# Layer-norm statistics moved to accumulator outputs on the Vector and Scalar engines, four W_up staging slots, and reordered down-projection passes and parameter loads

A Trainium2 kernel in raw Bass, reviewed for correctness before it was run.

## The reference

~~~python
import numpy as np
import jax
import jax.numpy as jnp
def _softmax(x, axis=-1):
    return jax.nn.softmax(x, axis=axis)
def _gelu(x):
    return jax.nn.gelu(x, approximate=True)
def _silu(x):
    return jax.nn.silu(x)
def _sigmoid(x):
    return jax.nn.sigmoid(x)
def _layernorm(x, axis=-1, eps=1e-05):
    m = jnp.mean(x, axis=axis, keepdims=True)
    v = jnp.var(x, axis=axis, keepdims=True)
    return (x - m) / jnp.sqrt(v + eps)
def _scatter_add(tgt, idx, src, axis=0):
    return tgt.at[idx].add(src)
def _segment_sum(src, seg, n):
    return jax.ops.segment_sum(src, seg, n)
kernel_name = 'mk_cond_seq_d1_seqx_r2_b93546'
def setup_inputs(seed: int=0):
    np.random.seed(seed)
    _w = jnp.asarray
    def _rec_inputs():
        import jax
        import jax.numpy as jnp
        _rk = jax.random.key(seed)
        x = -1.528e-05 + 0.9999 * jax.random.normal(jax.random.fold_in(_rk, 1), (8, 512, 1024), jnp.float32)
        _lenS = 512 - jax.random.randint(jax.random.fold_in(_rk, 7), (8,), 0, max(1, 512 // 4) + 1, jnp.int32)
        _lenS2 = 512 - jax.random.randint(jax.random.fold_in(_rk, 8), (8,), 0, max(1, 512 // 4) + 1, jnp.int32)
        itok_B_1_2 = jax.random.randint(jax.random.fold_in(_rk, 11), (8,), 1, 3, jnp.int32)
        return (x, itok_B_1_2)
    x, itok_B_1_2 = _rec_inputs()
    def _L0_cond_setup():
        import jax, jax.numpy as jnp
        import numpy as np
        H = 1024
        K = 512
        R = 3
        B = 8
        S = 1024
        LN_EPS = 1e-05
        key = jax.random.key(seed)
        ks = jax.random.split(key, 8)
        sd_d = 1.0 / np.sqrt(H)
        sd_u = 1.0 / np.sqrt(K)
        return {'role': jax.random.randint(ks[0], (B,), 0, R), 'hidden_states': jax.random.normal(ks[1], (B, S, H), dtype=jnp.float32), 'W_down': jax.random.uniform(ks[2], (R, H, K), jnp.float32, -sd_d, sd_d), 'b_down': jax.random.uniform(ks[3], (R, K), jnp.float32, -sd_d, sd_d), 'W_up': jax.random.uniform(ks[4], (R, K, H), jnp.float32, -sd_u, sd_u), 'b_up': jax.random.uniform(ks[5], (R, H), jnp.float32, -sd_u, sd_u), 'gamma': jnp.ones((R, H), jnp.float32), 'beta': jnp.zeros((R, H), jnp.float32)}
    _L0_cond_all = _L0_cond_setup()
    _L0_cond_in = {k: v for k, v in _L0_cond_all.items() if k in ('W_down', 'b_down', 'W_up', 'b_up', 'gamma', 'beta')}
    del _L0_cond_all
    return {'x': x, 'itok_B_1_2': itok_B_1_2, 'L0_cond_W_down': _L0_cond_in['W_down'], 'L0_cond_b_down': _L0_cond_in['b_down'], 'L0_cond_W_up': _L0_cond_in['W_up'], 'L0_cond_b_up': _L0_cond_in['b_up'], 'L0_cond_gamma': _L0_cond_in['gamma'], 'L0_cond_beta': _L0_cond_in['beta']}
def reference(x, itok_B_1_2, L0_cond_W_down, L0_cond_b_down, L0_cond_W_up, L0_cond_b_up, L0_cond_gamma, L0_cond_beta):
    import jax
    import jax.numpy as jnp
    def _L0_cond_ref(role, hidden_states, W_down, b_down, W_up, b_up, gamma, beta):
        import jax, jax.numpy as jnp
        import numpy as np
        H = 1024
        K = 512
        R = 3
        B = 8
        S = 1024
        LN_EPS = 1e-05
        h = jnp.einsum('bsh,bhk->bsk', hidden_states, W_down[role]) + b_down[role][:, None, :]
        h = jax.nn.gelu(h, approximate=False)
        u = jnp.einsum('bsk,bkh->bsh', h, W_up[role]) + b_up[role][:, None, :]
        y = hidden_states + u
        mean = jnp.mean(y, axis=-1, keepdims=True)
        var = jnp.mean(jnp.square(y - mean), axis=-1, keepdims=True)
        yn = (y - mean) * jax.lax.rsqrt(var + LN_EPS)
        return yn * gamma[role][:, None, :] + beta[role][:, None, :]
    x = _L0_cond_ref(itok_B_1_2, x, L0_cond_W_down, L0_cond_b_down, L0_cond_W_up, L0_cond_b_up, L0_cond_gamma, L0_cond_beta)
    return x
_drawn_inputs = setup_inputs
def setup_inputs(seed=0):
    import zlib
    import numpy as np
    out = dict(_drawn_inputs(seed))
    spreads = {'L0_cond_gamma': (1.0, 0.2), 'L0_cond_beta': (0.0, 0.1)}
    factors = {'L0_cond_b_down': 8.0}
    for name, (base, spread) in spreads.items():
        noise = np.random.default_rng([zlib.crc32(name.encode()), seed]).standard_normal(out[name].shape)
        drawn = base * np.exp(spread * noise) if base else spread * noise
        out[name] = jnp.asarray(drawn.astype(out[name].dtype))
    for name, factor in factors.items():
        out[name] = (out[name] * factor).astype(out[name].dtype)
    return out
~~~

## The kernel before

This version passed the check below.

~~~python
from contextlib import ExitStack
import concourse.bass as bass
from concourse import mybir
P = 128
LN_EPS = 1e-05
ALU = mybir.AluOpType
ACT = mybir.ActivationFunctionType
F32 = mybir.dt.float32
F32R = mybir.dt.float32r
I32 = mybir.dt.int32
def bass_role_adapter_layernorm(
    nc: bass.Bass,
    x: bass.AP,
    xT: bass.AP,
    roles: bass.AP,
    W_down: bass.AP,
    b_down_cols: bass.AP,
    W_up: bass.AP,
    b_up: bass.AP,
    gamma: bass.AP,
    beta: bass.AP,
    out: bass.AP,
):
    B, S, H = x.shape
    R, _, K = W_down.shape
    HC = H // P
    KC = K // P
    NT = S // P
    NLOAD = 4
    CPL = HC // NLOAD
    BANK = 512
    HALVES = H // BANK
    NSTAGE = 2
    assert KC == NLOAD and S == BANK and K == BANK and HALVES == 2 and NT == 4
    with ExitStack() as ctx:
        def sb(name, shape, dt):
            return ctx.enter_context(nc.sbuf_tensor(name, shape, dt))
        def sem(name):
            return ctx.enter_context(nc.semaphore(name))
        x_stage = sb("x_stage", [P, NSTAGE, CPL * S], F32)
        wd_stage = sb("wd_stage", [P, NSTAGE, CPL * K], F32)
        wu_stage = sb("wu_stage", [P, NSTAGE, H], F32)
        x_hi = sb("x_hi", [P, NLOAD, CPL * S], F32R)
        x_lo = sb("x_lo", [P, NLOAD, CPL * S], F32R)
        wd_hi = sb("wd_hi", [P, NLOAD, CPL * K], F32R)
        wd_lo = sb("wd_lo", [P, NLOAD, CPL * K], F32R)
        wu_hi = sb("wu_hi", [P, KC, H], F32R)
        wu_lo = sb("wu_lo", [P, KC, H], F32R)
        h_full = sb("h_full", [P, KC, S], F32)
        h_hi = sb("h_hi", [P, KC, S], F32R)
        h_lo = sb("h_lo", [P, KC, S], F32R)
        rows = sb("rows", [P, NT, H], F32)
        b_up_all = sb("b_up_all", [P, R * H], F32)
        gamma_all = sb("gamma_all", [P, R * H], F32)
        beta_all = sb("beta_all", [P, R * H], F32)
        b_down_all = sb("b_down_all", [P, R * KC], F32)
        roles_sb = sb("roles_sb", [1, B], I32)
        bn_parts = sb("bn_parts", [P, NT, HALVES, 6], F32)
        mean_var = sb("mean_var", [P, NT, 2], F32)
        var_eps = sb("var_eps", [P, NT], F32)
        rstd = sb("rstd", [P, NT], F32)
        eps = sb("eps", [P, 1], F32)
        minus_half = sb("minus_half", [P, 1], F32)
        down_ps = ctx.enter_context(nc.psum_tensor("down_ps", [P, KC, BANK], F32))
        up_ps = ctx.enter_context(nc.psum_tensor("up_ps", [P, 2, H], F32))
        roles_landed = sem("roles_landed")
        b_down_landed = sem("b_down_landed")
        b_up_landed = sem("b_up_landed")
        gamma_landed = sem("gamma_landed")
        beta_landed = sem("beta_landed")
        x_landed = [sem(f"x_landed{i}") for i in range(NSTAGE)]
        wd_landed = [sem(f"wd_landed{i}") for i in range(NSTAGE)]
        wu_landed = [sem(f"wu_landed{i}") for i in range(NSTAGE)]
        rows_landed = [sem(f"rows_landed{t}") for t in range(NT)]
        stored = [sem(f"stored{t}") for t in range(NT)]
        x_hi_ready = sem("x_hi_ready")
        wd_hi_ready = sem("wd_hi_ready")
        wu_hi_ready = sem("wu_hi_ready")
        h_full_ready = sem("h_full_ready")
        h_hi_ready = sem("h_hi_ready")
        x_split = sem("x_split")
        wd_split = sem("wd_split")
        wu_split = sem("wu_split")
        h_split = sem("h_split")
        d_part_used = sem("d_part_used")
        down_ready = sem("down_ready")
        up_ready = sem("up_ready")
        biased = sem("biased")
        summed = sem("summed")
        bn_ready = sem("bn_ready")
        mean_ready = sem("mean_ready")
        constants_ready = sem("constants_ready")
        var_eps_ready = sem("var_eps_ready")
        rstd_ready = sem("rstd_ready")
        scaled = sem("scaled")
        normed = sem("normed")
        def landed(batch, i):
            return 16 * ((NLOAD // NSTAGE) * batch + i // NSTAGE + 1)
        def load_role(eng, batch):
            return eng.value_load(roles_sb[0:1, bass.ds(batch, 1)], min_val=0, max_val=R - 1)
        def is_first(batch):
            return isinstance(batch, int) and batch == 0
        def is_last(batch):
            return isinstance(batch, int) and batch == B - 1
        block = ctx.enter_context(nc.Block())
        @block.sync
        def _(sp):
            def load_x_part(batch, i):
                sp.dma_start(x_stage[:, i % NSTAGE, :],
                             xT[batch].rearrange("(p n c) s -> p n (c s)", n=NLOAD, c=CPL)[:, i, :]
                             ).then_inc(x_landed[i % NSTAGE], 16)
            def load_wd_part(role, i):
                sp.dma_start(wd_stage[:, i % NSTAGE, :],
                             W_down[role].rearrange("(p n c) k -> p n (c k)", n=NLOAD, c=CPL)[:, i, :]
                             ).then_inc(wd_landed[i % NSTAGE], 16)
            def load_wu_part(role, i):
                sp.dma_start(wu_stage[:, i % NSTAGE, :],
                             W_up[role, i * P:(i + 1) * P, :]).then_inc(wu_landed[i % NSTAGE], 16)
            def load_rows(batch, t):
                sp.dma_start(rows[:, t, :], x[batch, t * P:(t + 1) * P, :]).then_inc(rows_landed[t], 16)
            def steps(b):
                first, last = is_first(b), is_last(b)
                role = load_role(sp, b)
                for i in range(NSTAGE, NLOAD):
                    sp.wait_ge(wu_split, KC * b + i - NSTAGE + 1)
                    load_wu_part(role, i)
                if not last:
                    next_role = load_role(sp, b + 1)
                    for i in range(NSTAGE):
                        sp.wait_ge(x_split, NLOAD * b + NLOAD - NSTAGE + i + 1)
                        load_x_part(b + 1, i)
                        sp.wait_ge(wd_split, NLOAD * b + NLOAD - NSTAGE + i + 1)
                        load_wd_part(next_role, i)
                for t in range(NT):
                    if not first:
                        sp.wait_ge(stored[t], 16 * b)
                    load_rows(b, t)
                if not last:
                    for i in range(NSTAGE, NLOAD):
                        sp.wait_ge(x_split, NLOAD * (b + 1) + i - NSTAGE + 1)
                        load_x_part(b + 1, i)
                        sp.wait_ge(wd_split, NLOAD * (b + 1) + i - NSTAGE + 1)
                        load_wd_part(next_role, i)
                    for i in range(NSTAGE):
                        sp.wait_ge(wu_split, KC * b + KC - NSTAGE + i + 1)
                        load_wu_part(next_role, i)
                for t in range(NT):
                    sp.wait_ge(normed, NT * b + t + 1)
                    sp.dma_start(out[b, t * P:(t + 1) * P, :], rows[:, t, :]).then_inc(stored[t], 16)
            sp.dma_start(roles_sb[:, :], roles).then_inc(roles_landed, 16)
            load_x_part(0, 0)
            sp.wait_ge(roles_landed, 16)
            first_role = load_role(sp, 0)
            load_wd_part(first_role, 0)
            load_x_part(0, 1)
            load_wd_part(first_role, 1)
            for i in range(NSTAGE, NLOAD):
                sp.wait_ge(x_split, i - NSTAGE + 1)
                load_x_part(0, i)
                sp.wait_ge(wd_split, i - NSTAGE + 1)
                load_wd_part(first_role, i)
            for i in range(NSTAGE):
                load_wu_part(first_role, i)
            sp.dma_start(b_down_all[:, :], b_down_cols).then_inc(b_down_landed, 16)
            for all_roles, param, param_landed in ((b_up_all, b_up, b_up_landed),
                                                   (gamma_all, gamma, gamma_landed),
                                                   (beta_all, beta, beta_landed)):
                row = param.rearrange("(a r) h -> a (r h)", a=1)
                sp.dma_start(all_roles[:, :], row.to_broadcast((P, R * H))).then_inc(param_landed, 16)
            steps(0)
            with sp.Fori(1, B - 1) as b:
                steps(b)
            steps(B - 1)
            for t in range(NT):
                sp.wait_ge(stored[t], 16 * B)
        @block.tensor
        def _(pe):
            def down(batch, n, c, kc, first, last):
                ks = slice(c * K + kc * P, c * K + (kc + 1) * P)
                ss = slice(c * S, (c + 1) * S)
                bank = down_ps[:, kc, :]
                pe.matmul(bank, wd_hi[:, n, ks], x_hi[:, n, ss], start=first, stop=False)
                pe.matmul(bank, wd_hi[:, n, ks], x_lo[:, n, ss], start=False, stop=False)
                return pe.matmul(bank, wd_lo[:, n, ks], x_hi[:, n, ss], start=False, stop=last)
            def up(t, kc):
                ts = slice(t * P, (t + 1) * P)
                half = [slice(i * BANK, (i + 1) * BANK) for i in range(HALVES)]
                for i in range(HALVES):
                    pe.matmul(up_ps[:, t % 2, half[i]], h_hi[:, kc, ts], wu_hi[:, kc, half[i]],
                              start=(kc == 0), stop=False)
                for i in range(HALVES):
                    pe.matmul(up_ps[:, t % 2, half[i]], h_hi[:, kc, ts], wu_lo[:, kc, half[i]],
                              start=False, stop=False)
                for i in range(HALVES):
                    mm = pe.matmul(up_ps[:, t % 2, half[i]], h_lo[:, kc, ts], wu_hi[:, kc, half[i]],
                                   start=False, stop=(kc == KC - 1))
                return mm
            def steps(b):
                first = is_first(b)
                if not first:
                    pe.wait_ge(h_split, KC * b)
                for n in range(NLOAD // 2):
                    pe.wait_ge(x_split, NLOAD * b + n + 1)
                    pe.wait_ge(wd_split, NLOAD * b + n + 1)
                    for kc in range(KC):
                        for c in range(CPL):
                            mm = down(b, n, c, kc, first=(n == 0 and c == 0), last=False)
                    mm.then_inc(d_part_used, 1)
                pe.wait_ge(x_split, NLOAD * (b + 1))
                pe.wait_ge(wd_split, NLOAD * (b + 1))
                for kc in range(KC):
                    for n in range(NLOAD // 2, NLOAD):
                        for c in range(CPL):
                            mm = down(b, n, c, kc, first=False, last=(n == NLOAD - 1 and c == CPL - 1))
                    mm.then_inc(down_ready, 1)
                for t in range(NT):
                    if t < 2:
                        if not first:
                            pe.wait_ge(summed, NT * b)
                    else:
                        pe.wait_ge(summed, NT * b + t - 1)
                    for kc in range(KC):
                        if t == 0:
                            pe.wait_ge(wu_split, KC * b + kc + 1)
                            pe.wait_ge(h_split, KC * b + kc + 1)
                        mm = up(t, kc)
                    mm.then_inc(up_ready, 1)
            steps(0)
            with pe.Fori(1, B - 1) as b:
                steps(b)
            steps(B - 1)
        @block.scalar
        def _(act):
            def round_x_part(batch, i):
                act.wait_ge(x_landed[i % NSTAGE], landed(batch, i))
                act.copy(x_hi[:, i, :], x_stage[:, i % NSTAGE, :]).then_inc(x_hi_ready, 1)
            def round_wd_part(batch, i):
                act.wait_ge(wd_landed[i % NSTAGE], landed(batch, i))
                act.copy(wd_hi[:, i, :], wd_stage[:, i % NSTAGE, :]).then_inc(wd_hi_ready, 1)
            def round_next_part(b, i):
                if i < NLOAD // 2:
                    act.wait_ge(d_part_used, (NLOAD // 2) * b + i + 1)
                else:
                    act.wait_ge(down_ready, KC * (b + 1))
                round_x_part(b + 1, i)
                round_wd_part(b + 1, i)
            def steps(b):
                first, last = is_first(b), is_last(b)
                role = load_role(act, b)
                if not first:
                    act.wait_ge(up_ready, NT * b)
                for i in range(KC):
                    act.wait_ge(wu_landed[i % NSTAGE], landed(b, i))
                    act.copy(wu_hi[:, i, :], wu_stage[:, i % NSTAGE, :]).then_inc(wu_hi_ready, 1)
                for kc in range(KC):
                    if not last and kc < NLOAD // 2:
                        round_next_part(b, kc)
                    act.wait_ge(down_ready, KC * b + kc + 1)
                    if not first:
                        act.wait_ge(h_split, KC * b)
                    bias = b_down_all[:, bass.ds(role * KC + kc, 1)]
                    act.activation(h_full[:, kc, :], down_ps[:, kc, :], ACT.Gelu,
                                   bias=bias).then_inc(h_full_ready, 1)
                    act.wait_ge(h_full_ready, KC * b + kc + 1)
                    act.copy(h_hi[:, kc, :], h_full[:, kc, :]).then_inc(h_hi_ready, 1)
                if not last:
                    for i in range(NLOAD // 2, NLOAD):
                        round_next_part(b, i)
            act.wait_ge(roles_landed, 16)
            for i in range(NLOAD):
                round_x_part(0, i)
                round_wd_part(0, i)
            act.wait_ge(b_down_landed, 16)
            steps(0)
            with act.Fori(1, B - 1) as b:
                steps(b)
            steps(B - 1)
        @block.gpsimd
        def _(pool):
            def steps(b):
                role = load_role(pool, b)
                for t in range(NT):
                    pool.wait_ge(b_up_landed, 16)
                    pool.wait_ge(rows_landed[t], 16 * (b + 1))
                    pool.tensor_tensor(rows[:, t, :], rows[:, t, :], b_up_all[:, bass.ds(role * H, H)],
                                       ALU.add).then_inc(biased, 1)
                for t in range(NT):
                    pool.wait_ge(mean_ready, NT * b + t + 1)
                    pool.tensor_tensor(var_eps[:, t:t + 1], mean_var[:, t, 1:2], eps[:, :],
                                       ALU.add).then_inc(var_eps_ready, 1)
                    pool.wait_ge(var_eps_ready, NT * b + t + 1)
                    pool.tensor_tensor(rstd[:, t:t + 1], var_eps[:, t:t + 1], minus_half[:, :],
                                       ALU.pow).then_inc(rstd_ready, 1)
            pool.memset(eps[:, :], LN_EPS).then_inc(constants_ready, 1)
            pool.memset(minus_half[:, :], -0.5).then_inc(constants_ready, 1)
            pool.wait_ge(constants_ready, 2)
            pool.wait_ge(roles_landed, 16)
            steps(0)
            with pool.Fori(1, B - 1) as b:
                steps(b)
            steps(B - 1)
        @block.vector
        def _(dve):
            def split_x_part(batch, i):
                dve.wait_ge(x_hi_ready, NLOAD * batch + i + 1)
                dve.tensor_tensor(x_lo[:, i, :], x_stage[:, i % NSTAGE, :], x_hi[:, i, :].bitcast(F32),
                                  ALU.subtract).then_inc(x_split, 1)
            def split_wd_part(batch, i):
                dve.wait_ge(wd_hi_ready, NLOAD * batch + i + 1)
                dve.tensor_tensor(wd_lo[:, i, :], wd_stage[:, i % NSTAGE, :], wd_hi[:, i, :].bitcast(F32),
                                  ALU.subtract).then_inc(wd_split, 1)
            def split_next_part(b, i):
                split_x_part(b + 1, i)
                split_wd_part(b + 1, i)
            def sum_tile(b, t):
                dve.wait_ge(biased, NT * b + t + 1)
                dve.wait_ge(up_ready, NT * b + t + 1)
                dve.tensor_tensor(rows[:, t, :], up_ps[:, t % 2, :], rows[:, t, :],
                                  ALU.add).then_inc(summed, 1)
            def norm_tile(b, t, role):
                tiles = NT * b + t + 1
                dve.wait_ge(summed, tiles)
                for i in range(HALVES):
                    stats = dve.bn_stats(bn_parts[:, t, i, :], rows[:, t, i * BANK:(i + 1) * BANK])
                stats.then_inc(bn_ready, 1)
                dve.wait_ge(gamma_landed, 16)
                dve.wait_ge(beta_landed, 16)
                dve.wait_ge(bn_ready, tiles)
                dve.bn_aggr(mean_var[:, t, :], bn_parts[:, t, :, :]).then_inc(mean_ready, 1)
                dve.wait_ge(mean_ready, tiles)
                dve.scalar_tensor_tensor(out=rows[:, t, :], in0=rows[:, t, :], scalar=mean_var[:, t, 0:1],
                                         in1=gamma_all[:, bass.ds(role * H, H)],
                                         op0=ALU.subtract, op1=ALU.mult).then_inc(scaled, 1)
                dve.wait_ge(rstd_ready, tiles)
                dve.wait_ge(scaled, tiles)
                dve.scalar_tensor_tensor(out=rows[:, t, :], in0=rows[:, t, :], scalar=rstd[:, t:t + 1],
                                         in1=beta_all[:, bass.ds(role * H, H)],
                                         op0=ALU.mult, op1=ALU.add).then_inc(normed, 1)
            def steps(b):
                first, last = is_first(b), is_last(b)
                role = load_role(dve, b)
                for i in range(KC):
                    dve.wait_ge(wu_hi_ready, KC * b + i + 1)
                    dve.tensor_tensor(wu_lo[:, i, :], wu_stage[:, i % NSTAGE, :], wu_hi[:, i, :].bitcast(F32),
                                      ALU.subtract).then_inc(wu_split, 1)
                for kc in range(KC):
                    if not last and kc < NLOAD // 2:
                        split_next_part(b, kc)
                    dve.wait_ge(h_hi_ready, KC * b + kc + 1)
                    dve.tensor_tensor(h_lo[:, kc, :], h_full[:, kc, :], h_hi[:, kc, :].bitcast(F32),
                                      ALU.subtract).then_inc(h_split, 1)
                for t in range(NT):
                    if not last and t < NLOAD // 2:
                        split_next_part(b, NLOAD // 2 + t)
                    sum_tile(b, t)
                    norm_tile(b, t, role)
            dve.wait_ge(roles_landed, 16)
            for i in range(NLOAD):
                split_x_part(0, i)
                split_wd_part(0, i)
            steps(0)
            with dve.Fori(1, B - 1) as b:
                steps(b)
            steps(B - 1)
def kernel(**inputs):
    import numpy as np
    import concourse.bacc as bacc
    from concourse.bass_utils import run_bass_kernel_spmd
    x = np.ascontiguousarray(inputs["x"])
    roles = np.ascontiguousarray(inputs["itok_B_1_2"])
    b_down = np.ascontiguousarray(inputs["L0_cond_b_down"])
    R, K = b_down.shape
    arrays = {
        "x": x,
        "xT": np.ascontiguousarray(x.transpose(0, 2, 1)),
        "roles": roles.reshape(1, -1),
        "W_down": np.ascontiguousarray(inputs["L0_cond_W_down"]),
        "b_down_cols": np.ascontiguousarray(b_down.reshape(R, K // P, P).transpose(2, 0, 1).reshape(P, -1)),
        "W_up": np.ascontiguousarray(inputs["L0_cond_W_up"]),
        "b_up": np.ascontiguousarray(inputs["L0_cond_b_up"]),
        "gamma": np.ascontiguousarray(inputs["L0_cond_gamma"]),
        "beta": np.ascontiguousarray(inputs["L0_cond_beta"]),
    }
    nc = bacc.Bacc("TRN2", target_bir_lowering=False, num_devices=1)
    args = [nc.dram_tensor(name, a.shape, mybir.dt.from_np(a.dtype), kind="ExternalInput").ap()
            for name, a in arrays.items()]
    out = nc.dram_tensor("out", x.shape, mybir.dt.from_np(x.dtype), kind="ExternalOutput").ap()
    bass_role_adapter_layernorm(nc, *args, out)
    result = run_bass_kernel_spmd(nc, [arrays], core_ids=[0])
    return result.results[0]["out"]
~~~

## The change

The rewrite removes the bn_stats and bn_aggr pair from the Vector engine. The residual add now emits each row's sum through `accum_out`, and the Scalar engine turns that into a negated mean and a variance with one Square activation that accumulates. W_up gets one staging slot and one semaphore per part, so a whole role's matrix can be prefetched. The tensor engine starts each early down-projection part on the rounded halves before the residual halves exist. Gamma and beta are loaded later, and normalising tile t-1 follows summing tile t so that the engines overlap.

~~~diff
--- before.py
+++ after.py
@@ -5,8 +5,9 @@
 LN_EPS = 1e-05
 ALU = mybir.AluOpType
 ACT = mybir.ActivationFunctionType
 F32 = mybir.dt.float32
+BF16 = mybir.dt.bfloat16
 F32R = mybir.dt.float32r
 I32 = mybir.dt.int32
 def bass_role_adapter_layernorm(
     nc: bass.Bass,
@@ -38,9 +39,9 @@
         def sem(name):
             return ctx.enter_context(nc.semaphore(name))
         x_stage = sb("x_stage", [P, NSTAGE, CPL * S], F32)
         wd_stage = sb("wd_stage", [P, NSTAGE, CPL * K], F32)
-        wu_stage = sb("wu_stage", [P, NSTAGE, H], F32)
+        wu_stage = sb("wu_stage", [P, KC, H], F32)
         x_hi = sb("x_hi", [P, NLOAD, CPL * S], F32R)
         x_lo = sb("x_lo", [P, NLOAD, CPL * S], F32R)
         wd_hi = sb("wd_hi", [P, NLOAD, CPL * K], F32R)
         wd_lo = sb("wd_lo", [P, NLOAD, CPL * K], F32R)
@@ -54,10 +55,13 @@
         gamma_all = sb("gamma_all", [P, R * H], F32)
         beta_all = sb("beta_all", [P, R * H], F32)
         b_down_all = sb("b_down_all", [P, R * KC], F32)
         roles_sb = sb("roles_sb", [1, B], I32)
-        bn_parts = sb("bn_parts", [P, NT, HALVES, 6], F32)
-        mean_var = sb("mean_var", [P, NT, 2], F32)
+        row_sum = sb("row_sum", [P, NT], F32)
+        neg_mean = sb("neg_mean", [P, NT], F32)
+        neg_mean_scaled = sb("neg_mean_scaled", [P, NT], F32)
+        squares = sb("squares", [P, H], BF16)
+        var = sb("var", [P, NT], F32)
         var_eps = sb("var_eps", [P, NT], F32)
         rstd = sb("rstd", [P, NT], F32)
         eps = sb("eps", [P, 1], F32)
         minus_half = sb("minus_half", [P, 1], F32)
@@ -69,9 +73,9 @@
         gamma_landed = sem("gamma_landed")
         beta_landed = sem("beta_landed")
         x_landed = [sem(f"x_landed{i}") for i in range(NSTAGE)]
         wd_landed = [sem(f"wd_landed{i}") for i in range(NSTAGE)]
-        wu_landed = [sem(f"wu_landed{i}") for i in range(NSTAGE)]
+        wu_landed = [sem(f"wu_landed{i}") for i in range(KC)]
         rows_landed = [sem(f"rows_landed{t}") for t in range(NT)]
         stored = [sem(f"stored{t}") for t in range(NT)]
         x_hi_ready = sem("x_hi_ready")
         wd_hi_ready = sem("wd_hi_ready")
@@ -86,10 +90,11 @@
         down_ready = sem("down_ready")
         up_ready = sem("up_ready")
         biased = sem("biased")
         summed = sem("summed")
-        bn_ready = sem("bn_ready")
+        scaled_mean_ready = sem("scaled_mean_ready")
         mean_ready = sem("mean_ready")
+        var_ready = sem("var_ready")
         constants_ready = sem("constants_ready")
         var_eps_ready = sem("var_eps_ready")
         rstd_ready = sem("rstd_ready")
         scaled = sem("scaled")
@@ -113,18 +118,17 @@
                 sp.dma_start(wd_stage[:, i % NSTAGE, :],
                              W_down[role].rearrange("(p n c) k -> p n (c k)", n=NLOAD, c=CPL)[:, i, :]
                              ).then_inc(wd_landed[i % NSTAGE], 16)
             def load_wu_part(role, i):
-                sp.dma_start(wu_stage[:, i % NSTAGE, :],
-                             W_up[role, i * P:(i + 1) * P, :]).then_inc(wu_landed[i % NSTAGE], 16)
+                sp.dma_start(wu_stage[:, i, :],
+                             W_up[role, i * P:(i + 1) * P, :]).then_inc(wu_landed[i], 16)
             def load_rows(batch, t):
                 sp.dma_start(rows[:, t, :], x[batch, t * P:(t + 1) * P, :]).then_inc(rows_landed[t], 16)
+            def load_param(all_roles, param, param_landed):
+                row = param.rearrange("(a r) h -> a (r h)", a=1)
+                sp.dma_start(all_roles[:, :], row.to_broadcast((P, R * H))).then_inc(param_landed, 16)
             def steps(b):
                 first, last = is_first(b), is_last(b)
-                role = load_role(sp, b)
-                for i in range(NSTAGE, NLOAD):
-                    sp.wait_ge(wu_split, KC * b + i - NSTAGE + 1)
-                    load_wu_part(role, i)
                 if not last:
                     next_role = load_role(sp, b + 1)
                     for i in range(NSTAGE):
                         sp.wait_ge(x_split, NLOAD * b + NLOAD - NSTAGE + i + 1)
@@ -134,16 +138,19 @@
                 for t in range(NT):
                     if not first:
                         sp.wait_ge(stored[t], 16 * b)
                     load_rows(b, t)
+                if first:
+                    load_param(gamma_all, gamma, gamma_landed)
+                    load_param(beta_all, beta, beta_landed)
                 if not last:
                     for i in range(NSTAGE, NLOAD):
                         sp.wait_ge(x_split, NLOAD * (b + 1) + i - NSTAGE + 1)
                         load_x_part(b + 1, i)
                         sp.wait_ge(wd_split, NLOAD * (b + 1) + i - NSTAGE + 1)
                         load_wd_part(next_role, i)
-                    for i in range(NSTAGE):
-                        sp.wait_ge(wu_split, KC * b + KC - NSTAGE + i + 1)
+                    for i in range(KC):
+                        sp.wait_ge(wu_split, KC * b + i + 1)
                         load_wu_part(next_role, i)
                 for t in range(NT):
                     sp.wait_ge(normed, NT * b + t + 1)
                     sp.dma_start(out[b, t * P:(t + 1) * P, :], rows[:, t, :]).then_inc(stored[t], 16)
@@ -158,31 +165,25 @@
                 sp.wait_ge(x_split, i - NSTAGE + 1)
                 load_x_part(0, i)
                 sp.wait_ge(wd_split, i - NSTAGE + 1)
                 load_wd_part(first_role, i)
-            for i in range(NSTAGE):
+            sp.dma_start(b_down_all[:, :], b_down_cols).then_inc(b_down_landed, 16)
+            for i in range(KC):
                 load_wu_part(first_role, i)
-            sp.dma_start(b_down_all[:, :], b_down_cols).then_inc(b_down_landed, 16)
-            for all_roles, param, param_landed in ((b_up_all, b_up, b_up_landed),
-                                                   (gamma_all, gamma, gamma_landed),
-                                                   (beta_all, beta, beta_landed)):
-                row = param.rearrange("(a r) h -> a (r h)", a=1)
-                sp.dma_start(all_roles[:, :], row.to_broadcast((P, R * H))).then_inc(param_landed, 16)
+            load_param(b_up_all, b_up, b_up_landed)
             steps(0)
             with sp.Fori(1, B - 1) as b:
                 steps(b)
             steps(B - 1)
             for t in range(NT):
                 sp.wait_ge(stored[t], 16 * B)
         @block.tensor
         def _(pe):
-            def down(batch, n, c, kc, first, last):
-                ks = slice(c * K + kc * P, c * K + (kc + 1) * P)
-                ss = slice(c * S, (c + 1) * S)
-                bank = down_ps[:, kc, :]
-                pe.matmul(bank, wd_hi[:, n, ks], x_hi[:, n, ss], start=first, stop=False)
-                pe.matmul(bank, wd_hi[:, n, ks], x_lo[:, n, ss], start=False, stop=False)
-                return pe.matmul(bank, wd_lo[:, n, ks], x_hi[:, n, ss], start=False, stop=last)
+            PASSES = ((wd_hi, x_hi), (wd_hi, x_lo), (wd_lo, x_hi))
+            def down(n, c, kc, down_pass, start=False, stop=False):
+                wd_part, x_part = PASSES[down_pass]
+                return pe.matmul(down_ps[:, kc, :], wd_part[:, n, c * K + kc * P:c * K + (kc + 1) * P],
+                                 x_part[:, n, c * S:(c + 1) * S], start=start, stop=stop)
             def up(t, kc):
                 ts = slice(t * P, (t + 1) * P)
                 half = [slice(i * BANK, (i + 1) * BANK) for i in range(HALVES)]
                 for i in range(HALVES):
@@ -199,20 +200,24 @@
                 first = is_first(b)
                 if not first:
                     pe.wait_ge(h_split, KC * b)
                 for n in range(NLOAD // 2):
-                    pe.wait_ge(x_split, NLOAD * b + n + 1)
-                    pe.wait_ge(wd_split, NLOAD * b + n + 1)
-                    for kc in range(KC):
-                        for c in range(CPL):
-                            mm = down(b, n, c, kc, first=(n == 0 and c == 0), last=False)
+                    parts = NLOAD * b + n + 1
+                    for down_pass, needs in enumerate(((x_hi_ready, wd_hi_ready), (x_split,), (wd_split,))):
+                        for part_ready in needs:
+                            pe.wait_ge(part_ready, parts)
+                        for kc in range(KC):
+                            for c in range(CPL):
+                                mm = down(n, c, kc, down_pass, start=(n == 0 and down_pass == 0 and c == 0))
                     mm.then_inc(d_part_used, 1)
                 pe.wait_ge(x_split, NLOAD * (b + 1))
                 pe.wait_ge(wd_split, NLOAD * (b + 1))
                 for kc in range(KC):
                     for n in range(NLOAD // 2, NLOAD):
                         for c in range(CPL):
-                            mm = down(b, n, c, kc, first=False, last=(n == NLOAD - 1 and c == CPL - 1))
+                            for down_pass in range(len(PASSES)):
+                                mm = down(n, c, kc, down_pass,
+                                          stop=(n == NLOAD - 1 and c == CPL - 1 and down_pass == len(PASSES) - 1))
                     mm.then_inc(down_ready, 1)
                 for t in range(NT):
                     if t < 2:
                         if not first:
@@ -243,16 +248,24 @@
                 else:
                     act.wait_ge(down_ready, KC * (b + 1))
                 round_x_part(b + 1, i)
                 round_wd_part(b + 1, i)
+            def variance(b, t):
+                tiles = NT * b + t + 1
+                act.wait_ge(summed, tiles)
+                act.mul(neg_mean_scaled[:, t:t + 1], row_sum[:, t:t + 1], -1.0 / H * H ** -0.5).then_inc(scaled_mean_ready, 1)
+                act.mul(neg_mean[:, t:t + 1], row_sum[:, t:t + 1], -1.0 / H).then_inc(mean_ready, 1)
+                act.wait_ge(scaled_mean_ready, tiles)
+                act.activation(squares[:, :], rows[:, t, :], ACT.Square, bias=neg_mean_scaled[:, t:t + 1],
+                               scale=H ** -0.5, accum_out=var[:, t:t + 1]).then_inc(var_ready, 1)
             def steps(b):
                 first, last = is_first(b), is_last(b)
                 role = load_role(act, b)
                 if not first:
                     act.wait_ge(up_ready, NT * b)
                 for i in range(KC):
-                    act.wait_ge(wu_landed[i % NSTAGE], landed(b, i))
-                    act.copy(wu_hi[:, i, :], wu_stage[:, i % NSTAGE, :]).then_inc(wu_hi_ready, 1)
+                    act.wait_ge(wu_landed[i], 16 * (b + 1))
+                    act.copy(wu_hi[:, i, :], wu_stage[:, i, :]).then_inc(wu_hi_ready, 1)
                 for kc in range(KC):
                     if not last and kc < NLOAD // 2:
                         round_next_part(b, kc)
                     act.wait_ge(down_ready, KC * b + kc + 1)
@@ -265,8 +278,10 @@
                     act.copy(h_hi[:, kc, :], h_full[:, kc, :]).then_inc(h_hi_ready, 1)
                 if not last:
                     for i in range(NLOAD // 2, NLOAD):
                         round_next_part(b, i)
+                for t in range(NT):
+                    variance(b, t)
             act.wait_ge(roles_landed, 16)
             for i in range(NLOAD):
                 round_x_part(0, i)
                 round_wd_part(0, i)
@@ -284,10 +299,10 @@
                     pool.wait_ge(rows_landed[t], 16 * (b + 1))
                     pool.tensor_tensor(rows[:, t, :], rows[:, t, :], b_up_all[:, bass.ds(role * H, H)],
                                        ALU.add).then_inc(biased, 1)
                 for t in range(NT):
-                    pool.wait_ge(mean_ready, NT * b + t + 1)
-                    pool.tensor_tensor(var_eps[:, t:t + 1], mean_var[:, t, 1:2], eps[:, :],
+                    pool.wait_ge(var_ready, NT * b + t + 1)
+                    pool.tensor_tensor(var_eps[:, t:t + 1], var[:, t:t + 1], eps[:, :],
                                        ALU.add).then_inc(var_eps_ready, 1)
                     pool.wait_ge(var_eps_ready, NT * b + t + 1)
                     pool.tensor_tensor(rstd[:, t:t + 1], var_eps[:, t:t + 1], minus_half[:, :],
                                        ALU.pow).then_inc(rstd_ready, 1)
@@ -314,24 +329,20 @@
                 split_wd_part(b + 1, i)
             def sum_tile(b, t):
                 dve.wait_ge(biased, NT * b + t + 1)
                 dve.wait_ge(up_ready, NT * b + t + 1)
-                dve.tensor_tensor(rows[:, t, :], up_ps[:, t % 2, :], rows[:, t, :],
-                                  ALU.add).then_inc(summed, 1)
+                dve.scalar_tensor_tensor(out=rows[:, t, :], in0=up_ps[:, t % 2, :], scalar=1.0,
+                                         in1=rows[:, t, :], op0=ALU.mult, op1=ALU.add,
+                                         accum_out=row_sum[:, t:t + 1]).then_inc(summed, 1)
             def norm_tile(b, t, role):
                 tiles = NT * b + t + 1
-                dve.wait_ge(summed, tiles)
-                for i in range(HALVES):
-                    stats = dve.bn_stats(bn_parts[:, t, i, :], rows[:, t, i * BANK:(i + 1) * BANK])
-                stats.then_inc(bn_ready, 1)
                 dve.wait_ge(gamma_landed, 16)
+                dve.wait_ge(mean_ready, tiles)
+                dve.wait_ge(var_ready, tiles)
+                dve.scalar_tensor_tensor(out=rows[:, t, :], in0=rows[:, t, :], scalar=neg_mean[:, t:t + 1],
+                                         in1=gamma_all[:, bass.ds(role * H, H)],
+                                         op0=ALU.add, op1=ALU.mult).then_inc(scaled, 1)
                 dve.wait_ge(beta_landed, 16)
-                dve.wait_ge(bn_ready, tiles)
-                dve.bn_aggr(mean_var[:, t, :], bn_parts[:, t, :, :]).then_inc(mean_ready, 1)
-                dve.wait_ge(mean_ready, tiles)
-                dve.scalar_tensor_tensor(out=rows[:, t, :], in0=rows[:, t, :], scalar=mean_var[:, t, 0:1],
-                                         in1=gamma_all[:, bass.ds(role * H, H)],
-                                         op0=ALU.subtract, op1=ALU.mult).then_inc(scaled, 1)
                 dve.wait_ge(rstd_ready, tiles)
                 dve.wait_ge(scaled, tiles)
                 dve.scalar_tensor_tensor(out=rows[:, t, :], in0=rows[:, t, :], scalar=rstd[:, t:t + 1],
                                          in1=beta_all[:, bass.ds(role * H, H)],
@@ -340,21 +351,24 @@
                 first, last = is_first(b), is_last(b)
                 role = load_role(dve, b)
                 for i in range(KC):
                     dve.wait_ge(wu_hi_ready, KC * b + i + 1)
-                    dve.tensor_tensor(wu_lo[:, i, :], wu_stage[:, i % NSTAGE, :], wu_hi[:, i, :].bitcast(F32),
+                    dve.tensor_tensor(wu_lo[:, i, :], wu_stage[:, i, :], wu_hi[:, i, :].bitcast(F32),
                                       ALU.subtract).then_inc(wu_split, 1)
                 for kc in range(KC):
                     if not last and kc < NLOAD // 2:
                         split_next_part(b, kc)
                     dve.wait_ge(h_hi_ready, KC * b + kc + 1)
                     dve.tensor_tensor(h_lo[:, kc, :], h_full[:, kc, :], h_hi[:, kc, :].bitcast(F32),
                                       ALU.subtract).then_inc(h_split, 1)
-                for t in range(NT):
-                    if not last and t < NLOAD // 2:
-                        split_next_part(b, NLOAD // 2 + t)
+                if not last:
+                    for i in range(NLOAD // 2, NLOAD):
+                        split_next_part(b, i)
+                for t in range(NT):
                     sum_tile(b, t)
-                    norm_tile(b, t, role)
+                    if t > 0:
+                        norm_tile(b, t - 1, role)
+                norm_tile(b, NT - 1, role)
             dve.wait_ge(roles_landed, 16)
             for i in range(NLOAD):
                 split_x_part(0, i)
                 split_wd_part(0, i)
~~~

## The check

The check is the build for the chip, then a run in the instruction-level simulator with its race detector on. The run must end, and the outputs must be finite and agree with the reference within bounds. The ways it can end:

A. it passes
B. a data race: two accesses to the same memory (SBUF, PSUM or DRAM) that nothing orders, a PSUM bank conflict among them
C. a semaphore race: a wait that different increments can meet, or an increment or clear that is not ordered with a wait and can change what the wait sees
D. deadlock or hang: instructions wait on each other for ever, whether the build finds the cycle, the simulator stops, or the run times out
E. NaN or inf turns up in an output or on the way
F. wrong values: finite, but they differ from the reference by more than the check allows
G. a read of memory that was never written or still holds another tile's data, or an access out of bounds
H. the build refuses the kernel: no space, an operand or instruction that the hardware rules do not allow, or a check of the builder such as low-precision accumulation
I. the chip stops the program with an error

## The review, before the run

**SBUF space.** With S=512, H=1024, CPL=2, the large tensors take the following per partition:
- x_stage 8, wd_stage 8 and wu_stage 16 KiB;
- the x and wd hi/lo tensors 64 KiB, and the wu hi/lo pair 32 KiB;
- the three h tensors 24 KiB, rows 16 KiB, and the three broadcast parameters 36 KiB.

That is 204 KiB. `squares` in BF16 adds 2 KiB and the small tensors about 350 bytes, giving about 206.3 KiB. The Trainium skill's SBUF page puts the usable size near 208 KiB. It fits with about 1.6 KiB to spare; an fp32 `squares` would not.

**wu_stage.** SP reloads slot i after `sp.wait_ge(wu_split, KC * b + i + 1)`. That split waited on `wu_hi_ready`, so both readers are finished. Each `wu_landed[i]` has one DMA in flight, and `16 * (b + 1)` matches one load per batch.

**Early down passes.** Pass 0 reads wd_hi and x_hi after `x_hi_ready` and `wd_hi_ready` reach 4b+n+1. Pass 1 adds `x_split` and pass 2 adds `wd_split`. `d_part_used` sits on the last matmul of pass 2, so it covers every read before ACT overwrites part n. Each kc has its own bank and exactly one start (n=0, pass 0, c=0). Bank reuse is still held by `pe.wait_ge(h_split, KC * b)`.

**row_sum.** DVE writes it and `summed` releases ACT. Before DVE rewrites it in the next batch, `norm_tile` has waited `mean_ready`. That increment is on the second mul, so both reads are finished.

**neg_mean, neg_mean_scaled.** The Square waits `scaled_mean_ready`, which closes the same-engine read after write. DVE waits `mean_ready`. ACT's next write to neg_mean waits for the next batch's `summed`, which DVE issues after the old norm.

**squares.** This tensor deserves a hard look, because every tile reuses it. Between two Squares, ACT waits on `scaled_mean_ready` from a mul that follows the earlier Square, so in-order completion covers the overwrite. The passing version already relied on this: only its second `bn_stats` signalled.

**var.** Pool waits `var_ready`. ACT's next write follows the next batch's `summed`, which follows `norm_tile`'s wait on `rstd_ready`, which follows Pool's read.

**rows.** ACT's Square reads the tile, and DVE overwrites it only after `dve.wait_ge(var_ready, tiles)`. The removed DVE self-wait on `summed` is implied through `mean_ready`. A reload waits `stored[t]`, after `normed`.

**up_ps.** PE waits summed ≥ 4b+t-1 before reusing a pair of banks at t=2 and t=3, and ≥ 4b at the start of a batch. ACT no longer needs these banks, and Square reads only SBUF.

**Deadlock.** ACT runs rounds 2 and 3, then variance 0 to 3. DVE runs splits 2 and 3, then sum 0, sum 1, norm 0, sum 2, norm 1, and so on. Norm 0 needs only sum 0's statistics. PE tile 2 needs only sum 0, and tile 3 needs only sum 1. SP issues x and wd parts 2 and 3 of b+1 after DVE's kc loop splits parts 0 and 1, before it waits on `normed`. Gamma and beta are issued in `steps(0)` before any store. The last batch skips every prefetch on all engines.

**Semaphores.** Each new compute semaphore has one incrementing engine, and waits are monotone.

**Numerics.** The scale is 1/32 and the bias is -mean/32, so the accumulated squares equal the population variance. `neg_mean` with `ALU.add` replaces the subtraction. The STT computes 1.0·psum+rows, and the accumulated value is the row sum. Accumulators are fp32; the BF16 dump is not read. Even summing rounded squares would move the variance only by about 1e-4 relative.

**Operand rules.** The STT has one PSUM tensor input, and all partitions start at 0.

Least trusted: the builder's handling of `accum_out` on `scalar_tensor_tensor`, together with the narrow SBUF margin.

A 0.86, B 0.04, C 0.01, D 0.02, E 0.01, F 0.02, G 0.01, H 0.03, I 0.00

Forecast: A

## The result

The version passed the check.

## Which parts matter

Each of these was run through the same check:

- the change without its part at lines 178 to 214 (from `def down(batch, n, c, kc, first, last):`) of the kernel before: passed the check

## Why

The version passed the build, the simulator run with the race detector, and the comparison. The orderings below are traced from the code. No slip named here was run.

**The reordered down passes.** Pass 0 reads only rounded halves and waits for `x_hi_ready` and `wd_hi_ready`. Pass 1 adds `x_split` and pass 2 adds `wd_split`, each to `NLOAD * b + n + 1`. The increment `mm.then_inc(d_part_used, 1)` stands after the pass loop, so it rides on the last matmul of pass 2. ACT overwrites early part n with the next batch's data only after that count. Had the increment moved into pass 0, ACT could overwrite `x_hi` while pass 2 still reads it.

**One start per bank.** The passes now enclose the kc loop, so a bank is visited in three separate rounds for each early part. The flag `start=(n == 0 and down_pass == 0 and c == 0)` is true once per bank and batch. Without the `down_pass` term, passes 1 and 2 would start again at n=0, c=0. By the Trainium skill's PSUM page, such a start clears the written bits of the bank and overwrites, so earlier products would be lost.

The change without its part at lines 178 to 214 of the earlier kernel, with those old lines kept, also passed. The remaining changes therefore pass with the old matmul order too, and do not depend on this part.

**The statistics chain.** `summed` rises when the accumulating add completes, and ACT waits on it before reading `row_sum`. The Square needs `neg_mean_scaled` from the same engine, and `act.wait_ge(scaled_mean_ready, tiles)` orders that read. `mean_ready` sits on the second `mul`, the one that writes `neg_mean`. On the first `mul` it would no longer show that `neg_mean` was written, and DVE would be held back only by its wait on `var_ready`, which the later Square raises.

**The in-place tile.** ACT's Square reads `rows[:, t, :]`, and DVE's first normalising instruction overwrites the same bytes. `dve.wait_ge(var_ready, tiles)` separates them. The arithmetic of that instruction needs only the mean, so this wait could look superfluous. Dropping it would leave a write racing ACT's read.

**Reused small buffers.** `var` is rewritten after the next batch's `summed`. DVE reaches that add only after `norm_tile` waited on `rstd_ready`, which follows Pool's read. `squares` is shared by all tiles. Before the next Square, ACT waits for a `scaled_mean_ready` increment from a `mul` that follows the earlier Square in its queue.

**Staging and parameters.** Each `wu_stage` slot is reloaded after `wu_split`, which follows both readers. All four first loads need no wait because the slots are distinct. In SP's code gamma and beta are issued inside `steps(0)`, ahead of the store loop that waits on `normed`. DVE's normalising code waits on `gamma_landed` before it can raise `normed`. Were the loads placed after the stores, SP would wait for DVE and DVE for a load SP had not issued.

**Numbers.** The Square receives scale 1/32 and bias −mean/32, so its 1024 accumulated values sum to the population variance. Omitting `H ** -0.5` from the bias would subtract the unscaled mean from scaled data. The result is read from fp32 `var`, not from BF16 `squares`.

**Space.** The large tensors take 206 KiB per partition, and the build accepted them.

The evidence does not show the exact space margin, which waits are strictly necessary, whether the new order is faster, or whether the simulator's accumulator sums values before or after rounding to BF16.

## On a chip

The pass does not show how ACT's Gelu and Square on a chip compare with the simulator's. The Trainium skill's page on ScalarE activation LUTs says the engine evaluates piecewise cubics within an error budget per function, while nothing shown says how the simulator computes them. No run on a chip and no timing is shown.

## The review in hindsight

The forecast was right. The deciding steps traced each new buffer to the wait that guards its next write. The most useful was "DVE overwrites it only after `dve.wait_ge(var_ready, tiles)`", since that wait protects ACT's read of the tile, although DVE itself does not read `var`.

The place trusted least, `accum_out` on `scalar_tensor_tensor` and the SBUF margin, was settled by the build and run rather than by reading.

There are small flaws. "ACT no longer needs these banks" suggests that ACT once read `up_ps`; in the earlier kernel the only PSUM tensor ACT read was `down_ps`, and `up_ps` was read by DVE. The small tensors were put at "about 350 bytes" without a count. Their plain sizes come to 184 bytes, so the figure silently assumes padding. The 1e-4 bound on summing rounded squares was asserted, not derived. None of these affects the forecast.

## What to carry to other kernels

When a statistic moves to another engine, look for waits that now keep an in-place write behind the new reader, not only waits that deliver the value. When an accumulation loop is reordered, count the starts per PSUM bank again and check that the release increment still follows the last read. When a load is moved later, place it in its engine's code order against any wait that depends on it.
